# A change to a kernel

A Trainium2 kernel in raw Bass. Each change is traced through the code before it is run; then its result is given, and at the end why.

## The inputs

From the reference program:

~~~python
kernel_name = 'mk_xattn_ffn_d1_seqx_r4_ae64a7'
~~~

The reference program's inputs, by name, type and shape:

~~~text
x: float32 [4, 512, 512]
ctx_1024: float32 [4, 512, 256]
L0_xattn_in_proj_w: float32 [512, 256]
L0_xattn_conv_w: float32 [512, 1, 4]
L0_xattn_conv_b: float32 [512]
L0_xattn_x_proj_w: float32 [48, 512]
L0_xattn_dt_proj_w: float32 [512, 16]
L0_xattn_dt_proj_b: float32 [512]
L0_xattn_A_log: float32 [512, 16]
L0_xattn_D: float32 [512]
L0_ffn_factors: float32 [8, 512, 512]
L0_ffn_bias: float32 [512]
~~~

## The kernel

This version passes the check below. Parts that the changes do not touch are left out, as marked.

~~~python
from contextlib import ExitStack
import concourse.bass as bass
from concourse import mybir
ALU = mybir.AluOpType
ACT = mybir.ActivationFunctionType
F32 = mybir.dt.float32
BF16 = mybir.dt.bfloat16
P = 128
BATCH, L, DM = 4, 512, 256
DI, N, TAPS, RANK = 512, 16, 4, 16
KB = DI // P
CB = DM // P
FR = 8
PAIRS = N // 2
STEPS = BATCH * KB
EPS = 1e-5
H_RING = 8
BC_ROW = 32
BIAS_ROWS = (0, 64, 96)
WARM_UP = 32
SCALE_SLOTS = (4, 5, 6, 7)
CENTRE_SLOTS = (2, 4, 5, 6)
MEAN, VAR, NORM, TURN, EVAC, LAYER, FINAL = range(7)
RAW_STATS = {8: ((12, 5), (12, 6), (12, 7)), 9: ((13, 2), (13, 2), (13, 3)),
             10: ((13, 4), (13, 5), (13, 5)), 11: ((13, 6), (13, 7), (13, 7))}
RAW_LAYER = {8: (13, -1), 9: (13, 2), 10: (14, -1), 11: (14, 1)}
RAW_FINAL = {8: (13, 2), 9: (13, 7), 10: (14, 2), 11: (14, 5)}
RAW_BIAS = {8: (13, 1), 9: (13, 4), 10: (13, 7), 11: (14, 2)}
W_ORDER = ((2, 0), (2, 1), (2, 2), (2, 3), (3, 3), (3, 0), (3, 1), (3, 2))
W_STEP = (10, 11, 11, 12, 12, 13, 14, 15)
POLY_BELOW = 2.0 ** -7
RESET = 1e28
SLOWEST = -1e-25
TENSOR_CONV = (5, 6, 7, 8, 9)
EARLY_POOL_C = (0, 4)
EARLY_SUM_ORDER = (1, 0, 2, 3, 5, 4, 6, 7)
POOL_C = (0, 2, 4)
LAST_POOL_C = (0, 2, 3)
SUM_ORDER = (1, 0, 3, 2, 5, 4, 6, 7)
LAST_SUM_ORDER = (1, 0, 2, 4, 3, 5, 6, 7)
C_LAG = 3
TENSOR_RESIDUAL = (0, 1, 2, 6, 8)
SQ_SCALE = 3.0 ** -0.5
def build(nc, x, ctxT, w_inT, channel, x_projT, dt_wT, factors, bias, out):
    bc_dram = nc.dram_tensor("bc_scratch", (BATCH, 2 * N, L), F32, kind="Internal").ap()
    with ExitStack() as ctx:
        def sb(name, shape, dt=F32):
            return ctx.enter_context(nc.sbuf_tensor(name, shape, dt))
        def ps(name, shape):
            return ctx.enter_context(nc.psum_tensor(name, shape, F32))
        def sem(name):
            return ctx.enter_context(nc.semaphore(name))
        ident = sb("ident", [P, P])
        diag_d = sb("diag_d", [P, KB, P])
        ones = sb("ones", [P, P], BF16)
        bias_parts = sb("bias_parts", [P, DI], BF16)
        w_in = sb("w_in", [P, CB, DI])
        chan = sb("chan", [P, KB, TAPS + 2 + N])
        cw = chan[:, :, 0:TAPS]
        cb = chan[:, :, TAPS]
        dsk = chan[:, :, TAPS + 1]
        a_log = chan[:, :, TAPS + 2:]
        w_x = sb("w_x", [P, KB, 2 * N + BC_ROW])
        w_dt = sb("w_dt", [P, DI])
        a_neg = sb("a_neg", [P, KB, N])
        fsum = sb("fsum", [P, KB, DI])
        ctx_sb = sb("ctx_sb", [P, CB, L])
        x1 = sb("x1", [P, BATCH * KB * DI])
# ... lines 69 to 85 left out
        xnT = sb("xnT", [P, KB, P])
        row_b = sb("row_b", [P, DI])
        mean_w = sb("mean_w", [P, P])
        bias_row = xn
# ... lines 90 to 97 left out
        work0 = ps("work0", [P, L])
        work1 = ps("work1", [P, L])
        work2 = ps("work2", [P, L])
        w_x_landed, w_dt_landed, bias_landed, ch_landed = (
# ... lines 102 to 118 left out
        f_landed = sem("f_landed")
        f_scaled = sem("f_scaled")
        in_mm = sem("in_mm")
        tap = sem("tap")
# ... lines 123 to 135 left out
        b_landed = [sem(f"b_landed{j}") for j in range(PAIRS)]
        c_landed = [sem(f"c_landed{j}") for j in range(PAIRS)]
        d_mm, d_relu, d_abs, d_exp, d_sq, d_far, d_ln, d_poly, d_log, d_dt, d_dtu = (
            sem(f"d_{n}") for n in ("mm", "relu", "abs", "exp", "sq", "far", "ln", "poly", "log", "dt", "dtu"))
        y_init = sem("y_init")
        exp_done = sem("exp_done")
        mulb = sem("mulb")
        scanned = sem("scanned")
        mulc = sem("mulc")
        pmulc = sem("pmulc")
        summed = sem("summed")
        gated = sem("gated")
        y_turned = sem("y_turned")
        x1_added = sem("x1_added")
        t_mean, t_var, t_lnv, t_expv, t_nb, t_xn, t_turned, t_xnT, t_ffn, t_final = (
            sem(f"t_{n}") for n in ("mean", "var", "lnv", "expv", "nb", "xn", "turned", "xnT", "ffn", "final"))
        z_bn, z_aggr, z_mean, z_var, z_lnv, z_expv, z_bias, z_late, z_mm, z_final = (
            sem(f"z_{n}") for n in ("bn", "aggr", "mean", "var", "lnv", "expv", "bias", "late", "mm", "final"))
        half_gated, half_turned, half_added = (sem(f"half_{n}") for n in ("gated", "turned", "added"))
        w_turned = sem("w_turned")
        w_evac = sem("w_evac")
        mean_w_ready = sem("mean_w_ready")
        f_mean = sem("f_mean")
        f_mean_evac = sem("f_mean_evac")
        f_centred = sem("f_centred")
        row_landed = sem("row_landed")
        r_mm = sem("r_mm")
        r_bias = sem("r_bias")
        r_final = sem("r_final")
        first_stored = sem("first_stored")
        out_stored = sem("out_stored")
        def x1_block(b, k):
            return x1[:, bass.ds(b * (KB * DI) + k * DI, DI)]
        tap_diag = x1[:, (BATCH - 1) * KB * DI:].rearrange("p (k t d) -> p k t d", k=KB, t=TAPS)
        x_in = row_b
        first_banks = [work0, work1, work2, y]
        z_bank = [work2[:], work1[:], work0[:], dA[:, 0, 1, :]]
        turn_bank = [dA[:, 0, 0, :], dA[:, 1, 0, :]]
        half_cols = [slice(half * (L // 2), (half + 1) * (L // 2)) for half in range(2)]
        half_rows = [slice(half * (KB // 2), (half + 1) * (KB // 2)) for half in range(2)]
        conv_order = [(0, 1), (0, 2), (0, 3), (1, 1), (1, 2), (2, 1), (1, 3), (2, 2), (3, 1), (2, 3), (3, 2), (3, 3)]
        conv_order += [(n, i) for n in range(KB, STEPS) if n not in TENSOR_CONV for i in range(1, TAPS)]
        first_bc = dA[0:BC_ROW + 2 * N, 0, 0, :]
        first_spread = [("b", 1), ("c", 1), ("b", 2), ("c", 0), ("b", 3), ("c", 3), ("b", 4), ("c", 2), ("b", 5),
                        ("c", 5), ("b", 6), ("c", 4), ("b", 7), ("c", 6), ("c", 7), ("b", 0)]
        def conv_count(n, i=TAPS - 1):
            return conv_order.index((n, i)) + 1
        def blocks_at(part, s, at):
            early = {t: ((t + KB, 5), (t + KB, 6), (t + KB, 7), (t + KB + 1, 0), (t + KB + 1, 4),
                         (t + KB + 2, -1), (t + KB + 2, 2)) for t in range(2 * KB)}
            for t in (KB - 2, 2 * KB - 2):
                early[t] = early[t][:FINAL] + ((t + KB + 2, 3),)
            early[KB - 1] = early[KB - 1][:EVAC] + ((2 * KB, 5),) + early[KB - 1][LAYER:]
            early[2 * KB - 1] = early[2 * KB - 1][:LAYER] + ((3 * KB, 5), (3 * KB + 1, 1))
            if part <= NORM:
                early.update(RAW_STATS)
            return [t for t, parts in early.items() if parts[part] == (s, at)]
        def turned_by(s):
            return sum(at <= s for at in W_STEP)
        def w_at(s):
            return [w for w, at in zip(W_ORDER, W_STEP) if at == s]
        def rows_T(b, k):
            return x1_block(0, k) if b == 2 else acc[:, k, :]
        def on_pool(p):
            s, j = divmod(p, PAIRS)
            return j in (LAST_POOL_C if s == STEPS - 1 else EARLY_POOL_C if s < KB else POOL_C)
        def sum_order(s):
            return LAST_SUM_ORDER if s == STEPS - 1 else EARLY_SUM_ORDER if s < KB else SUM_ORDER
        def tensor_convs(n):
            return sum(m <= n for m in TENSOR_CONV)
        def wait_conv(eng, n):
            eng.wait_ge(conv, sum(m <= n for m, i in conv_order))
            if tensor_convs(n) > 0:
                eng.wait_ge(conv_evac, tensor_convs(n))
        def pool_products(p):
            return sum(on_pool(q) for q in range(p + 1))
        def dve_products(p):
            return p + 1 - pool_products(p)
        def wait_product(eng, p):
            if on_pool(p):
                eng.wait_ge(pmulc, pool_products(p))
            else:
                eng.wait_ge(mulc, dve_products(p))
        def sums_to_free(p):
            return p // PAIRS * PAIRS + sum_order(p // PAIRS).index(p % PAIRS) + 1
        def dt_bank(n):
            return y if n == 0 else work2
        def e_bank(n):
            return dA[:, 0, 0, :] if n == 0 else work2[:]
        def x1_columns(b, k):
            return x1[:, bass.ds(b * (KB * DI), KB * DI)].rearrange("p (t d) -> p t d", t=KB)[:, :, k * P:(k + 1) * P]
        block = ctx.enter_context(nc.Block())
        @block.sync
        def _(sp):
# ... lines 230 to 238 left out
            def load_x(b):
                if b > 0:
                    sp.wait_ge(x_landed, b * 16)
                sp.dma_start(x1[:, b * KB * DI:(b + 1) * KB * DI].rearrange("p (t d) -> p t d", t=KB),
                             x[b].rearrange("(t p) d -> p t d", p=P)).then_inc(x_landed, 16)
# ... lines 244 to 249 left out
            def spread_bc(b):
# ... lines 251 to 255 left out
                def spread_b(j):
                    sp.dma_start(b_rep[:, j].rearrange("p i l -> p (i l)"),
                                 rows[:, 2 * j * L:(2 * j + 2) * L].to_broadcast([P, 2 * L])
                                 ).then_inc(b_landed[j], 16)
                def spread_c(j):
                    sp.dma_start(c_rep[:, j].rearrange("p i l -> p (i l)"),
                                 rows[:, (N + 2 * j) * L:(N + 2 * j + 2) * L].to_broadcast([P, 2 * L])
                                 ).then_inc(c_landed[j], 16)
                if b == 0:
                    for kind, j in first_spread:
                        if kind == "b":
                            spread_b(j)
                        else:
                            spread_c(j)
                    return
                for j in range(PAIRS + 1):
                    if j < PAIRS:
                        sp.wait_ge(mulb, b * (KB * PAIRS) - PAIRS + j + 1)
                        spread_b(j)
                    if j > 0:
                        wait_product(sp, b * (KB * PAIRS) - PAIRS + j - 1)
                        spread_c(j - 1)
            def store(b, k):
                if b < BATCH - 2:
                    sp.wait_ge(t_final, b * KB + k + 1)
                elif b < BATCH - 1:
                    sp.wait_ge(r_final, k + 1)
                else:
                    sp.wait_ge(z_final, k + 1)
                sp.dma_start(out[bass.ds(b, 1), k * P:(k + 1) * P, :].rearrange("b p d -> (b p) d"),
                             x1_block(b, k)).then_inc(first_stored if b == 0 else out_stored, 16)
            spread_bc(0)
            for b in range(BATCH):
                if b + 2 == BATCH - 1:
                    sp.wait_ge(conv_mm, len(TENSOR_CONV))
                if b + 2 < BATCH:
                    load_x(b + 2)
                if b == 2:
                    sp.wait_ge(f_centred, KB)
                    sp.dma_start(row_b[:], bias.to_broadcast([P, DI])).then_inc(row_landed, 16)
                if b >= 2:
                    store(b - 2, KB - 1)
                if b >= 1:
                    store(b - 1, 0)
                if b + 2 < BATCH:
                    sp.wait_ge(in_mm, (b + 2) * KB)
                    sp.wait_ge(ctx_landed, (b + 1) * 16)
                    sp.dma_start(ctx_sb[:], ctxT[:, b + 2, :].rearrange("(c p) l -> p c l", p=P)
                                 ).then_inc(ctx_landed, 16)
                if b >= 1:
                    store(b - 1, 1)
                if b + 1 < BATCH:
                    spread_bc(b + 1)
                if b >= 1:
                    store(b - 1, 2)
            store(BATCH - 2, KB - 1)
            for k in range(KB):
                store(BATCH - 1, k)
            sp.wait_ge(first_stored, KB * 16)
            sp.wait_ge(out_stored, (STEPS - KB) * 16)
        @block.tensor
        def _(pe):
            def in_proj(bank, k, first=False):
                for c in range(CB):
                    if first:
                        pe.wait_ge(first_ctx_landed[c], 16)
                        pe.wait_ge(w_in_first, 16)
                    mm = pe.matmul(bank[:], w_in[:, c, k * P:(k + 1) * P], ctx_sb[:, c, :],
                                   start=(c == 0), stop=(c == CB - 1))
                mm.then_inc(in_mm, 1)
            def tensor_conv(n):
                k = n % KB
                pe.wait_ge(tap_diag_ready, KB)
                pe.wait_ge(tap, n + 1)
                if tensor_convs(n) > 1:
                    pe.wait_ge(conv_evac, tensor_convs(n) - 1)
                for i in range(TAPS):
                    mm = pe.matmul(work1[:, i:L], tap_diag[:, k, TAPS - 1 - i, :], x_in[:, 0:L - i], start=(i == 0),
                                   stop=(i == TAPS - 1))
                mm.then_inc(conv_mm, 1)
            def x_proj(b):
                for k in range(KB):
                    if b == 0:
                        pe.wait_ge(u_done, k + 1)
                    mm = pe.matmul(first_bc if b == 0 else work2[0:2 * N + BC_ROW, :], w_x[:, k, :], u[:, b % 2, k, :], start=(k == 0),
                                   stop=(k == KB - 1))
                mm.then_inc(x_mm, 1)
            def dt_proj(n):
                if n >= 2:
                    pe.wait_ge(d_dt, n)
                pe.matmul(dt_bank(n)[:], w_dt[0:BC_ROW, n % KB * P:(n % KB + 1) * P], dt_low[0:BC_ROW, :], start=True, stop=True
                          ).then_inc(d_mm, 1)
            def turn_y(s):
                b, k = divmod(s, KB)
                if s in TENSOR_RESIDUAL:
                    pe.wait_ge(x_landed, (b + 1) * 16)
                    pe.matmul(work0[:].rearrange("p (t d) -> p t d", t=KB), ident[:], x1_columns(b, k),
                              start=True, stop=False)
                    pe.wait_ge(gated, s + 1)
                    for t in range(KB):
                        mm = pe.matmul(work0[:, t * P:(t + 1) * P], yg[:, t * P:(t + 1) * P], ident[:], start=False,
                                       stop=(t == KB - 1))
                    mm.then_inc(y_turned, 1)
                    return
                pe.wait_ge(gated, s + 1)
                for t in range(KB):
                    tr = pe.transpose(work0[:, t * P:(t + 1) * P], yg[:, t * P:(t + 1) * P], ident[:])
                tr.then_inc(y_turned, 1)
            def turn_y_half(half):
                pe.wait_ge(half_gated, half + 1)
                for i in range(KB // 2):
                    t = half * (KB // 2) + i
                    tr = pe.transpose(turn_bank[half][:, i * P:(i + 1) * P], yg[:, t * P:(t + 1) * P], ident[:])
                tr.then_inc(half_turned, 1)
            def turn_xn(t):
                pe.wait_ge(t_xn, t + 1)
                if t > 0:
                    pe.wait_ge(t_final, t)
                for k in range(KB):
                    tr = pe.transpose(work1[:, k * P:(k + 1) * P], xn[:, k * P:(k + 1) * P], ident[:])
                tr.then_inc(t_turned, 1)
            def turn_w(s, w):
                b, k = w
                pe.wait_ge(x1_added, s)
                if W_ORDER.index(w) > 0:
                    pe.wait_ge(w_evac, W_ORDER.index(w))
                for t in range(KB):
                    tr = pe.transpose(work0[:, t * P:(t + 1) * P], x1_columns(b, k)[:, t, :], ident[:])
                tr.then_inc(w_turned, 1)
            def raw_layer(t):
                pe.wait_ge(w_evac, W_ORDER.index((2, KB - 1)) + 1)
                if t == 2 * KB:
                    pe.wait_ge(t_final, 2 * KB)
                else:
                    pe.wait_ge(r_final, t - 2 * KB)
                for k in range(KB):
                    mm = pe.matmul(work1[:], rows_T(2, k)[:, t % KB * P:(t % KB + 1) * P], fsum[:, k, :],
                                   start=(k == 0), stop=(k == KB - 1))
                mm.then_inc(r_mm, 1)
            def z_layer(t, ks):
                for k in ks:
                    pe.wait_ge(w_evac, W_ORDER.index((3, k)) + 1)
                    mm = pe.matmul(z_bank[t], rows_T(3, k)[:, t * P:(t + 1) * P], fsum[:, k, :],
                                   start=(k == 0), stop=(k == KB - 1))
                if KB - 1 in ks:
                    mm.then_inc(z_mm, 1)
            def factor_mean():
                pe.wait_ge(f_landed, FR * 16)
                pe.wait_ge(mean_w_ready, 1)
                pe.wait_ge(conv_evac, len(TENSOR_CONV))
                for k in range(KB):
                    mm = pe.matmul(work1[:], mean_w[:], fsum[:, k, :], start=(k == 0), stop=(k == KB - 1))
                mm.then_inc(f_mean, 1)
            def last_layer(t):
                pe.wait_ge(t_xnT, t + 1)
                for k in range(KB):
                    pe.matmul(work1[:], xnT[:, k, :], fsum[:, k, :], start=(k == 0), stop=False)
                pe.matmul(work1[:], ones[:], bias_parts[:], start=False, stop=False)
                pe.matmul(work1[:], ident[:], x1_block(t // KB, t % KB), start=False, stop=True).then_inc(t_ffn, 1)
            def state_sum(s, j):
                wait_product(pe, s * PAIRS + j)
                for i in range(2):
                    mm = pe.matmul(y[:], ident[:], h[:, (s * PAIRS + j) % H_RING, i, :], start=False,
                                   stop=(j == sum_order(s)[-1] and i == 1))
                mm.then_inc(summed, 1)
            def last_sum():
                done = dve_products(STEPS * PAIRS - 1)
                for i in range(2):
                    pe.wait_ge(mulc, done + i)
                    mm = pe.matmul(y[:], ident[:], h[:, (STEPS * PAIRS - 1) % H_RING, i, :], start=False, stop=(i == 1))
                mm.then_inc(summed, 1)
            def step(s):
                b, k = divmod(s, KB)
                nu = s + KB + 2
                new_batch = k == KB - 2 and b + 1 < BATCH
                for t in blocks_at(LAYER, s, -1):
                    last_layer(t)
                for t in [t for t in RAW_LAYER if RAW_LAYER[t] == (s, -1)]:
                    raw_layer(t)
                if s > 0:
                    if turned_by(s - 1) > 0:
                        pe.wait_ge(w_evac, turned_by(s - 1))
                    if s + KB + 1 in TENSOR_CONV:
                        pe.wait_ge(tap, s + KB + 2)
                        tensor_conv(s + KB + 1)
                    else:
                        pe.wait_ge(conv, conv_count(min(s + KB + 1, STEPS - 1)))
                    turn_y(s - 1)
                else:
                    pe.wait_ge(d_dt, 1)
                pe.matmul(y[:], diag_d[:, k, :], u[:, b % 2, k, :], start=True, stop=False).then_inc(y_init, 1)
                if s == 0:
                    tensor_conv(KB + 1)
                if s == STEPS - 1:
                    for w in w_at(s):
                        turn_w(s, w)
                for i, j in enumerate(sum_order(s)):
                    if s * PAIRS + j < STEPS * PAIRS - 1:
                        state_sum(s, j)
                    else:
                        last_sum()
                    for t in blocks_at(TURN, s, i):
                        turn_xn(t)
                    if i in (1 + k % 2, 4) and s < STEPS - 1:
                        for w in w_at(s)[i // 4:i // 4 + 1]:
                            turn_w(s, w)
                    if i == 1 and nu < STEPS:
                        pe.wait_ge(ctx_landed, nu // KB * 16)
                        if s > 0:
                            pe.wait_ge(x1_added, s)
                        else:
                            pe.wait_ge(conv, conv_count(KB))
                        in_proj(work0, nu % KB)
                    if s == KB and i == 2:
                        factor_mean()
                    if i == 2 and not new_batch and s + 2 < STEPS:
                        dt_proj(s + 2)
                    if i == 2 and new_batch:
                        pe.wait_ge(d_dt, s + 2)
                        pe.wait_ge(u_done, s + KB + 2)
                        x_proj(b + 1)
                    for t in blocks_at(LAYER, s, i):
                        last_layer(t)
                    for t in [t for t in RAW_LAYER if RAW_LAYER[t] == (s, i)]:
                        raw_layer(t)
                    if s == STEPS - 2 and i == 4:
                        pe.wait_ge(d_dt, STEPS)
                        z_layer(0, (0, 1))
                    if s == STEPS - 2 and i == 6:
                        pe.wait_ge(r_final, KB)
                        z_layer(1, (0, 1))
                    if s == STEPS - 1 and i == 1:
                        pe.wait_ge(w_evac, len(W_ORDER))
                        z_layer(2, (0, 1, 2))
                    if s == STEPS - 1 and i == 3:
                        z_layer(0, (2,))
                        z_layer(1, (2,))
                    if s == STEPS - 1 and i == 6:
                        pe.wait_ge(mulc, dve_products(STEPS * PAIRS - 2))
                        z_layer(3, (0,))
                    if i == 5 and new_batch:
# ... lines 497 to 500 left out
            for _ in range(WARM_UP):
                pe.matmul(y[:, 0:P], ones[:], ones[:], start=True, stop=True)
            for k in range(KB):
                if k == 1:
# ... lines 505 to 517 left out
            for i in range(2):
                row = BC_ROW + i
                mm = pe.matmul(dA[:, 1, i, :], ident[0:BC_ROW + 2 * N, row:row + 1].to_broadcast([BC_ROW + 2 * N, P]),
                               bc[:], start=True, stop=True)
            mm.then_inc(b_first, 1)
            in_proj(work1, 1)
            dt_proj(1)
            pe.wait_ge(diag_ready, KB)
            for s in range(STEPS):
                if s == KB + 2:
                    pe.wait_ge(f_scaled, KB)
                    pe.wait_ge(bias_split, 3)
                step(s)
# ... lines 531 to 539 left out
        def _(act):
            def conv_tap(bank, n):
                act.wait_ge(in_mm, n + 1)
                if n >= KB:
                    act.wait_ge(u_done, n - KB + 1)
                act.activation(acc[:, n % KB, :], bank[:], ACT.Identity, bias=cb[:, n % KB:n % KB + 1],
                               scale=cw[:, n % KB, TAPS - 1:TAPS]).then_inc(tap, 1)
            def x_in_copy(bank, n):
                act.wait_ge(in_mm, n + 1)
                if tensor_convs(n) > 1:
                    act.wait_ge(conv_mm, tensor_convs(n) - 1)
                act.activation(x_in[:], bank[:], ACT.Copy).then_inc(tap, 1)
            def conv_out(n):
                act.wait_ge(conv_mm, tensor_convs(n))
                act.wait_ge(u_done, n - KB + 1)
                act.activation(acc[:, n % KB, :], work1[:], ACT.Identity, bias=cb[:, n % KB:n % KB + 1]
                               ).then_inc(conv_evac, 1)
            def first_silu(k):
                act.wait_ge(conv, conv_count(k))
                act.activation(u[:, 0, k, :], acc[:, k, :], ACT.Silu).then_inc(u_done, 1)
            def silu_batch(b):
                wait_conv(act, b * KB + KB - 1)
                if b >= 2:
                    act.wait_ge(y_init, (b - 1) * KB)
                    act.wait_ge(d_dtu, (b - 1) * KB)
                act.activation(u[:, b % 2], acc[:], ACT.Silu).then_inc(u_done, KB)
            def gate_batch(b):
                act.wait_ge(g_nb, (b + 1) * KB)
                if b > 0:
                    act.wait_ge(gated, b * KB)
                for k in range(KB):
                    act.activation(gate[:, k, :], x1_block(b, k), ACT.Silu, bias=g_r[:, 2, k:k + 1],
                                   scale=g_r[:, 1, k:k + 1]).then_inc(g_done, 1)
            def minus_mean(mv, b, k, scratch, done):
                act.activation(scratch, x1_block(b, k), ACT.Copy, scale=-1.0 / DI, accum_out=mv[:, k, 0:1]
                               ).then_inc(done, 1)
            def var_sum(mv, b, k, scratch, after, n, done):
                act.wait_ge(after, n)
                act.activation(scratch, x1_block(b, k), ACT.Square, bias=mv[:, k, 0:1], accum_out=mv[:, k, 1:2]
                               ).then_inc(done, 1)
            def lnv(r, mv, ks, after, n, done, scale=1.0):
                act.wait_ge(after, n)
                act.activation(r[:, 0, ks], mv[:, ks, 1], ACT.Ln, bias=eps_col, scale=scale).then_inc(done, 1)
            def nb(r, mv, k, after, n, done):
                act.wait_ge(after, n)
                act.activation(r[:, 2, k:k + 1], mv[:, k, 0:1], ACT.Identity, scale=r[:, 1, k:k + 1]
                               ).then_inc(done, 1)
            def expv(r, ks, after, n, done):
                act.wait_ge(after, n)
                act.activation(r[:, 1, ks], r[:, 0, ks], ACT.Exp, scale=-0.5).then_inc(done, 1)
            def norm(dst, b, k, r, done):
                act.activation(dst, x1_block(b, k), ACT.Identity, bias=r[:, 2, k:k + 1],
                               scale=r[:, 1, k:k + 1]).then_inc(done, 1)
            def x_evac(b):
                act.wait_ge(x_mm, b + 1)
                if b > 0:
                    act.wait_ge(bc_stored, b * 16)
                    act.wait_ge(d_mm, b * KB)
                source = first_bc if b == 0 else work2
                act.activation(bc[BC_ROW:BC_ROW + 2 * N, :], source[BC_ROW:BC_ROW + 2 * N, :], ACT.Copy
                               ).then_inc(bc_evac, 1)
                if b > 0:
                    act.activation(dt_low[0:RANK, :], work2[0:RANK, :], ACT.Copy).then_inc(dtl_evac, 1)
            def softplus_signs(n):
                act.wait_ge(d_mm, n + 1)
                if n > 0:
                    act.wait_ge(d_dt, n)
                if n >= 2:
                    act.wait_ge(exp_done, (n - 1) * (2 * PAIRS))
                    act.wait_ge(dt_reset, n - 1)
                act.activation(dt[:, n % 2, :], dt_bank(n)[:], ACT.Relu).then_inc(d_relu, 1)
                act.wait_ge(d_relu, n)
                act.activation(dt_bank(n)[:], dt_bank(n)[:], ACT.Abs).then_inc(d_abs, 1)
            def first_abs():
                act.wait_ge(d_mm, 1)
                act.activation(q_dt[:], y[:], ACT.Abs).then_inc(d_abs, 1)
                act.wait_ge(bc_evac, 1)
                act.wait_ge(dtl_evac, 1)
            def softplus_parts(n):
                act.wait_ge(d_abs, n + 1)
                act.activation(e_bank(n), q_dt[:] if n == 0 else e_bank(n), ACT.Exp, scale=-1.0).then_inc(d_exp, 1)
                act.wait_ge(d_exp, n + 1)
                act.activation(q_dt[:], e_bank(n), ACT.Square, scale=SQ_SCALE, bias=sq_col).then_inc(d_sq, 1)
                act.activation(l_dt[:], e_bank(n), ACT.Abs, bias=below_col).then_inc(d_far, 1)
                act.wait_ge(d_far, n + 1)
                act.activation(l_dt[:], l_dt[:], ACT.Ln, bias=above_col).then_inc(d_ln, 1)
            def w_copy(w):
                act.wait_ge(w_turned, W_ORDER.index(w) + 1)
                if w[0] == 2:
                    act.wait_ge(first_stored, KB * 16)
                else:
                    act.wait_ge(u_done, STEPS)
                act.activation(rows_T(*w), work0[:], ACT.Copy).then_inc(w_evac, 1)
            def t_xn_(t):
                act.wait_ge(t_nb, t + 1)
                norm(xn[:], t // KB, t % KB, t_r, t_xn)
            def t_xnT_(t):
                act.wait_ge(t_turned, t + 1)
                if t > 0:
                    act.wait_ge(t_ffn, t)
                act.activation(xnT[:].rearrange("p k l -> p (k l)"), work1[:], ACT.Copy).then_inc(t_xnT, 1)
            def t_final_(t):
                act.wait_ge(t_ffn, t + 1)
                act.activation(x1_block(t // KB, t % KB), work1[:], ACT.Copy).then_inc(t_final, 1)
            def x1_evac(s):
                b, k = divmod(s, KB)
                act.wait_ge(y_turned, s + 1)
                act.wait_ge(g_done, (b + 1) * KB)
                act.activation(x1_columns(b, k), work0[:].rearrange("p (t d) -> p t d", t=KB), ACT.Copy
                               ).then_inc(x1_added, 1)
            def decay(s, k, j, i):
                act.activation(dA[:, j % 2, i, :], dt[:, k % 2, :], ACT.Exp,
                               scale=a_neg[:, k, 2 * j + i:2 * j + i + 1]).then_inc(exp_done, 1)
            def decays(s, k, j):
                p = s * PAIRS + j
                if p == 1:
                    act.wait_ge(mulb_first, 1)
                if p >= 2 and on_pool(p - 2):
                    act.wait_ge(scanned, p - 1)
                elif p >= 2:
                    act.wait_ge(mulc, dve_products(p - 2))
                decay(s, k, j, 0)
                decay(s, k, j, 1)
            def step(s):
                b, k = divmod(s, KB)
                nu = s + KB + 2
                is_u, is_g, is_d = nu < STEPS, b + 1 < BATCH, s + 1 < STEPS
                for j in range(PAIRS):
                    decays(s, k, j)
                    if s == KB + 1 and j in SCALE_SLOTS:
                        i = SCALE_SLOTS.index(j)
                        act.wait_ge(f_centred, i + 1)
                        act.activation(fsum[:, i, :], fsum[:, i, :], ACT.Copy, scale=FR ** -0.5).then_inc(f_scaled, 1)
                    if j == 0 and is_d:
                        softplus_signs(s + 1)
                    if j == 1 and is_d:
                        softplus_parts(s + 1)
                    if s == 0 and j == 1:
                        x_in_copy(work1, KB + 1)
                        for i in range(KB):
                            nb(g_r, g_mv, i, g_expv, 1, g_nb)
                    if s == KB and j == 7:
                        act.wait_ge(f_mean, 1)
                        act.activation(row_b[:], work1[:], ACT.Copy).then_inc(f_mean_evac, 1)
                    for t in blocks_at(FINAL, s, j):
                        t_final_(t)
                    if s == 0 and j == 5:
                        conv_out(KB + 1)
                    if j == 2 and s > 0 and s + KB + 1 in TENSOR_CONV:
                        conv_out(s + KB + 1)
                    if j == (4 if k == 0 and s > 0 else 2) and is_g:
                        act.wait_ge(x_landed, (b + 2) * 16)
                        act.wait_ge(g_nb, (b + 1) * KB)
                        minus_mean(g_mv, b + 1, k, g_scratch, g_mean)
                    if j == 3 and s - 1 in TENSOR_RESIDUAL:
                        x1_evac(s - 1)
                    if j == 3 and k == KB - 2 and b + 1 < BATCH:
                        act.preload_act_table_set("silu_and_others")
                        silu_batch(b + 1)
                        act.preload_act_table_set("natural_log_exp_and_others")
                    if j == (5 if k == 0 and s > 0 else 4 - k % 2) and is_g:
                        var_sum(g_mv, b + 1, k, g_scratch, g_mean, s + 1, g_var)
                    if j in (2 if s == STEPS - 1 else 4 if s == STEPS - 2 else 6 if s == STEPS - 3 else 5, 7):
                        for w in w_at(s)[j // 7:j // 7 + 1]:
                            w_copy(w)
                    for t in blocks_at(EVAC, s, j):
                        if is_g:
                            act.wait_ge(g_var, s + 1)
                        t_xnT_(t)
# ... lines 709 to 771 left out
        def _(dve):
            def conv_part(bank, n, i):
                if i == 1:
                    dve.wait_ge(tap, n + 1)
                else:
                    dve.wait_ge(conv, conv_count(n, i - 1))
                k = n % KB
                dve.scalar_tensor_tensor(out=acc[:, k, i:L], in0=bank[:, 0:L - i],
                                         scalar=cw[:, k, TAPS - 1 - i:TAPS - i], in1=acc[:, k, i:L],
                                         op0=ALU.mult, op1=ALU.add).then_inc(conv, 1)
            def stats(stat, b, k, done):
                dve.bn_stats(stat[:, k, :], x1_block(b, k)).then_inc(done, 1)
            def aggr(mv, stat, k, after, n, done):
                dve.wait_ge(after, n)
                dve.bn_aggr(mv[:, k, :], stat[:, k, :]).then_inc(done, 1)
            def softplus_poly(n):
                dve.wait_ge(d_sq, n + 1)
                dve.wait_ge(d_far, n + 1)
                dve.scalar_tensor_tensor(out=e_bank(n), in0=q_dt[:], scalar=13.0 / 16.0, in1=e_bank(n),
                                         op0=ALU.add, op1=ALU.mult).then_inc(d_poly, 1)
            def softplus_sum(n):
                dve.wait_ge(d_ln, n + 1)
                dve.wait_ge(d_poly, n + 1)
                dve.tensor_tensor(l_dt[:] if n == 0 else e_bank(n), e_bank(n), l_dt[:], ALU.min).then_inc(d_log, 1)
                dve.wait_ge(d_log, n + 1)
                if n == 0:
                    dve.scalar_tensor_tensor(out=dt[:, 0, :], in0=y[:], scalar=0.0, in1=l_dt[:], op0=ALU.max,
                                             op1=ALU.add).then_inc(d_dt, 1)
                    return
                dve.tensor_tensor(dt[:, n % 2, :], dt_bank(n)[:], dt[:, n % 2, :], ALU.add).then_inc(d_dt, 1)
            def raw_final(t):
                dve.wait_ge(r_mm, t - 2 * KB + 1)
                dve.wait_ge(r_bias, t - 2 * KB + 1)
                dve.wait_ge(t_expv, t + 1)
                dve.scalar_tensor_tensor(out=x1_block(2, t % KB), in0=work1[:], scalar=t_r[:, 1, t % KB:t % KB + 1],
                                         in1=x1_block(2, t % KB), op0=ALU.mult, op1=ALU.add).then_inc(r_final, 1)
            def scan(s, j):
                dve.wait_ge(exp_done, (s * PAIRS + j) * 2 + 2)
                if s * PAIRS + j == 0:
                    dve.wait_ge(mulb_first, 1)
                else:
                    dve.wait_ge(mulb, s * PAIRS + j + 1)
                pair = h[:, (s * PAIRS + j) % H_RING].rearrange("p i l -> p (i l)")
                decay = dA[:, j % 2].rearrange("p i l -> p (i l)")
                dve.tensor_tensor_scan(pair if on_pool(s * PAIRS + j) else decay, decay, pair, 0.0, ALU.mult, ALU.add
                                       ).then_inc(scanned, 1)
            def times_c(b, s, j):
                dve.wait_ge(scanned, s * PAIRS + j + 1)
                dve.wait_ge(c_landed[j], (b + 1) * 16)
                dve.tensor_tensor(h[:, (s * PAIRS + j) % H_RING], dA[:, j % 2], c_rep[:, j], ALU.mult
                                  ).then_inc(mulc, 1)
            def gate_y(s):
                dve.wait_ge(summed, (s + 1) * PAIRS)
                dve.wait_ge(g_done, s + 1)
                if s > 0:
                    dve.wait_ge(y_turned, s)
                dve.tensor_tensor(yg[:], y[:], gate[:, s % KB, :], ALU.mult).then_inc(gated, 1)
            def last_times_c():
                p = STEPS * PAIRS - 1
                dve.wait_ge(scanned, p + 1)
                dve.wait_ge(c_landed[PAIRS - 1], BATCH * 16)
                for i in range(2):
                    dve.tensor_tensor(h[:, p % H_RING, i, :], dA[:, (PAIRS - 1) % 2, i, :], c_rep[:, PAIRS - 1, i, :],
                                      ALU.mult).then_inc(mulc, 1)
            def gate_half(half):
                cols = half_cols[half]
                dve.wait_ge(summed, STEPS * PAIRS)
                dve.wait_ge(g_done, BATCH * KB)
                dve.wait_ge(y_turned, STEPS - 1)
                dve.tensor_tensor(yg[:, cols], y[:, cols], gate[:, KB - 1, cols], ALU.mult).then_inc(half_gated, 1)
            def add_half(half):
                columns = x1_columns(BATCH - 1, KB - 1)[:, half_rows[half], :]
                dve.wait_ge(half_turned, half + 1)
                dve.tensor_tensor(columns, turn_bank[half][:, 0:L // 2].rearrange("p (t d) -> p t d", t=KB // 2), columns,
                                  ALU.add).then_inc(half_added, 1)
            def add_x1(s):
                b, k = divmod(s, KB)
                dve.wait_ge(y_turned, s + 1)
                dve.wait_ge(g_done, (b + 1) * KB)
                dve.tensor_tensor(x1_columns(b, k), work0[:].rearrange("p (t d) -> p t d", t=KB),
                                  x1_columns(b, k), ALU.add).then_inc(x1_added, 1)
            def step(s):
                b, k = divmod(s, KB)
# ... lines 855 to 894 left out
            for k in range(KB):
                dve.tensor_scalar(diag_d[:, k, :], ident[:], dsk[:, k:k + 1], None, ALU.mult).then_inc(diag_ready, 1)
            dve.wait_ge(x_mm, 1)
            dve.tensor_copy(dt_low[0:RANK, :], first_bc[0:RANK, :]).then_inc(dtl_evac, 1)
# ... lines 899 to 928 left out
            for t in range(KB):
# ... lines 930 to 932 left out
                dve.scalar_tensor_tensor(out=x1_block(BATCH - 1, t), in0=z_bank[t], scalar=t_r[:, 1, t:t + 1],
                                         in1=u[:, 0, t, :], op0=ALU.mult, op1=ALU.add).then_inc(z_final, 1)
        @block.gpsimd
        def _(pool):
            def dt_times_u(n, k):
                pool.wait_ge(d_dt, n + 1)
                pool.wait_ge(u_done, n + 1)
                pool.tensor_tensor(dtu[:, k % 2, :], dt[:, k % 2, :], u[:, n // KB % 2, k, :], ALU.mult).then_inc(d_dtu, 1)
                pool.wait_ge(d_dtu, n + 1)
                pool.memset(dt[:, k % 2, 0:1], RESET).then_inc(dt_reset, 1)
            def times_c(p):
                pool.wait_ge(scanned, p + 1)
                pool.wait_ge(c_landed[p % PAIRS], (p // (KB * PAIRS) + 1) * 16)
                pool.tensor_tensor(h[:, p % H_RING], h[:, p % H_RING], c_rep[:, p % PAIRS], ALU.mult
                                   ).then_inc(pmulc, 1)
            def times_b(b, s, k, j):
                pool.wait_ge(b_landed[j], (b + 1) * 16)
                if s * PAIRS + j >= H_RING:
                    pool.wait_ge(summed, sums_to_free(s * PAIRS + j - H_RING))
                pool.tensor_tensor(h[:, (s * PAIRS + j) % H_RING], b_rep[:, j],
                                   dtu[:, k % 2, :].unsqueeze(1).to_broadcast([P, 2, L]), ALU.mult
                                   ).then_inc(mulb, 2 if s == 0 and j == 1 else 1)
            def split_bias(i, part):
                rows = slice(BIAS_ROWS[i], P)
                if part == 0:
                    if i == 0:
                        pool.wait_ge(bias_landed, 16 * len(BIAS_ROWS))
                    else:
                        pool.wait_ge(bias_rest, i)
                    pool.tensor_copy(bias_parts[rows, :], bias_row[rows, :]).then_inc(bias_split, 1)
                else:
                    pool.wait_ge(bias_split, i)
                    pool.tensor_tensor(bias_row[rows, :], bias_row[rows, :], bias_parts[rows, :], ALU.subtract
                                      ).then_inc(bias_rest, 1)
            def load_factor(r):
                src = factors[r]
                whole = fsum[:].rearrange("p k e -> p (k e)")
                if r == 0:
                    pool.dma_start(whole, src).then_inc(f_landed, 16)
                else:
                    pool.wait_ge(f_landed, r * 16)
                    pool.dma_start(whole, src, accum_op=ALU.add).then_inc(f_landed, 16)
            def centre(k):
                pool.wait_ge(f_mean_evac, 1)
                pool.tensor_tensor(fsum[:, k, :], fsum[:, k, :], row_b[:], ALU.subtract).then_inc(f_centred, 1)
            def late_column(half):
                cols = half_cols[half]
                pool.wait_ge(half_gated, half + 1)
                pool.wait_ge(w_evac, W_ORDER.index((3, KB - 1)) + 1)
                pool.tensor_tensor(acc[:, KB - 1, cols], acc[:, KB - 1, cols], yg[:, cols], ALU.add
                                   ).then_inc(z_late, 1)
            def raw_bias(t):
                pool.wait_ge(t_var, t + 1)
                pool.wait_ge(w_turned, W_ORDER.index((2, KB - 1)) + 1)
                pool.wait_ge(row_landed, 16)
                pool.tensor_tensor(x1_block(2, t % KB), x1_block(2, t % KB), row_b[:], ALU.add).then_inc(r_bias, 1)
            def with_bias(cols):
                pool.wait_ge(row_landed, 16)
                rows = x1[:, (BATCH - 1) * KB * DI:].rearrange("p (t d) -> p t d", t=KB)
                pool.tensor_tensor(u[:, 0, :, cols], rows[:, :, cols],
                                   row_b[:, cols].unsqueeze(1).to_broadcast([P, KB, cols.stop - cols.start]), ALU.add
                                   ).then_inc(z_bias, 1)
            def step(s):
                b, k = divmod(s, KB)
                for j in range(PAIRS):
                    p = s * PAIRS + j
                    if j % 4 == 1 and s + j // 4 > 0 and 2 * s + j // 4 < FR:
                        load_factor(2 * s + j // 4)
                    if s == KB + 1 and j in CENTRE_SLOTS:
                        centre(CENTRE_SLOTS.index(j))
                    for t in [t for t in RAW_BIAS if RAW_BIAS[t] == (s, j)]:
                        raw_bias(t)
                    if p > 0:
                        times_b(b, s, k, j)
                    if p >= C_LAG and on_pool(p - C_LAG):
                        times_c(p - C_LAG)
                if s + 1 < STEPS:
                    dt_times_u(s + 1, (k + 1) % KB)
            pool.memset(ident[:], 0.0).then_inc(ident_zero, 1)
            pool.wait_ge(ident_zero, 1)
            pool.affine_select(out=ident[:], in_=ident[:], compare_op=ALU.not_equal, fill=1.0, base=0,
                               pattern=[[-1, P]], channel_multiplier=1).then_inc(ident_ready, 1)
            pool.wait_ge(ident_ready, 1)
            pool.wait_ge(ch_landed, 16)
            for k in range(KB):
                pool.tensor_tensor(tap_diag[:, k], ident[:].unsqueeze(1).to_broadcast([P, TAPS, P]),
                                   cw[:, k, :].unsqueeze(2).to_broadcast([P, TAPS, P]), ALU.mult).then_inc(tap_diag_ready, 1)
            pool.wait_ge(x_landed, 16)
            load_factor(0)
            for i in range(2 * len(BIAS_ROWS) - 1):
                split_bias((i + 1) // 2, i % 2)
            pool.wait_ge(bias_split, len(BIAS_ROWS))
            for s in range(STEPS):
                pool.wait_ge(d_dtu, s + 1)
                step(s)
# ... lines 1028 to 1037 left out
def kernel(**inputs):
# ... lines 1039 to 1046 left out
    arrays = {
# ... lines 1048 to 1053 left out
        "dt_wT": np.concatenate([a["L0_xattn_dt_proj_w"].T, a["L0_xattn_dt_proj_b"][None]]),
        "factors": a["L0_ffn_factors"].reshape(FR, KB, P, DI).transpose(0, 2, 1, 3).reshape(FR, P, KB * DI),
        "bias": a["L0_ffn_bias"].reshape(1, DI),
    }
    arrays = {n: np.ascontiguousarray(v) for n, v in arrays.items()}
    nc = bacc.Bacc("TRN2", target_bir_lowering=False, num_devices=1)
    args = [nc.dram_tensor(n, v.shape, mybir.dt.from_np(v.dtype), kind="ExternalInput").ap()
            for n, v in arrays.items()]
    out = nc.dram_tensor("out", (BATCH, L, DI), F32, kind="ExternalOutput").ap()
    build(nc, *args, out)
    r = run_bass_kernel_spmd(nc, [arrays], core_ids=[0])
    return r.results[0]["out"]
~~~

## The check

Each version is built for the chip and then run in the instruction-level simulator with its race detector on. The run must end, and the outputs must be finite and agree with the reference within bounds. A version can fail by a data race, a semaphore race, a deadlock, NaN or inf, wrong values, a read of memory that it has not written, or a refusal by the build. The simulator fills memory that was never written with NaN and refuses most reads of bytes that still belong to an earlier tile.

## Change 1, to the kernel above

~~~diff
--- before.py
+++ after.py
@@ -18,8 +18,9 @@
 BC_ROW = 32
 BIAS_ROWS = (0, 64, 96)
 WARM_UP = 32
-SCALE_SLOTS = (4, 5, 6, 7)
-CENTRE_SLOTS = (2, 4, 5, 6)
+SCALE_SLOTS = (1, 2, 6, 7)
+CENTRE_SLOTS = (4, 6)
+TENSOR_CENTRE = 2
 MEAN, VAR, NORM, TURN, EVAC, LAYER, FINAL = range(7)
 RAW_STATS = {8: ((12, 5), (12, 6), (12, 7)), 9: ((13, 2), (13, 2), (13, 3)),
              10: ((13, 4), (13, 5), (13, 5)), 11: ((13, 6), (13, 7), (13, 7))}
@@ -35,8 +36,10 @@
 EARLY_POOL_C = (0, 4)
 EARLY_SUM_ORDER = (1, 0, 2, 3, 5, 4, 6, 7)
 POOL_C = (0, 2, 4)
+MIDDLE_POOL_C = (0, 2, 4, 5)
 LAST_POOL_C = (0, 2, 3)
 SUM_ORDER = (1, 0, 3, 2, 5, 4, 6, 7)
+MIDDLE_SUM_ORDER = (1, 0, 3, 2, 4, 6, 5, 7)
 LAST_SUM_ORDER = (1, 0, 2, 4, 3, 5, 6, 7)
 C_LAG = 3
 TENSOR_RESIDUAL = (0, 1, 2, 6, 8)
@@ -158,6 +161,7 @@
         f_mean = sem("f_mean")
         f_mean_evac = sem("f_mean_evac")
         f_centred = sem("f_centred")
+        f_summed = sem("f_summed")
         row_landed = sem("row_landed")
         r_mm = sem("r_mm")
         r_bias = sem("r_bias")
@@ -186,6 +190,7 @@
             for t in (KB - 2, 2 * KB - 2):
                 early[t] = early[t][:FINAL] + ((t + KB + 2, 3),)
             early[KB - 1] = early[KB - 1][:EVAC] + ((2 * KB, 5),) + early[KB - 1][LAYER:]
+            early[0] = early[0][:TURN] + ((KB + 1, 2),) + early[0][EVAC:]
             early[2 * KB - 1] = early[2 * KB - 1][:LAYER] + ((3 * KB, 5), (3 * KB + 1, 1))
             if part <= NORM:
                 early.update(RAW_STATS)
@@ -198,9 +203,9 @@
             return x1_block(0, k) if b == 2 else acc[:, k, :]
         def on_pool(p):
             s, j = divmod(p, PAIRS)
-            return j in (LAST_POOL_C if s == STEPS - 1 else EARLY_POOL_C if s < KB else POOL_C)
+            return j in (LAST_POOL_C if s == STEPS - 1 else EARLY_POOL_C if s < KB else MIDDLE_POOL_C if s == KB + 1 else POOL_C)
         def sum_order(s):
-            return LAST_SUM_ORDER if s == STEPS - 1 else EARLY_SUM_ORDER if s < KB else SUM_ORDER
+            return LAST_SUM_ORDER if s == STEPS - 1 else EARLY_SUM_ORDER if s < KB else MIDDLE_SUM_ORDER if s == KB + 1 else SUM_ORDER
         def tensor_convs(n):
             return sum(m <= n for m in TENSOR_CONV)
         def wait_conv(eng, n):
@@ -291,7 +296,8 @@
                 if b + 2 < BATCH:
                     load_x(b + 2)
                 if b == 2:
-                    sp.wait_ge(f_centred, KB)
+                    sp.wait_ge(f_summed, TENSOR_CENTRE)
+                    sp.wait_ge(f_centred, KB - TENSOR_CENTRE)
                     sp.dma_start(row_b[:], bias.to_broadcast([P, DI])).then_inc(row_landed, 16)
                 if b >= 2:
                     store(b - 2, KB - 1)
@@ -371,6 +377,8 @@
                 pe.wait_ge(t_xn, t + 1)
                 if t > 0:
                     pe.wait_ge(t_final, t)
+                else:
+                    pe.wait_ge(f_scaled, TENSOR_CENTRE)
                 for k in range(KB):
                     tr = pe.transpose(work1[:, k * P:(k + 1) * P], xn[:, k * P:(k + 1) * P], ident[:])
                 tr.then_inc(t_turned, 1)
@@ -406,6 +414,12 @@
                 for k in range(KB):
                     mm = pe.matmul(work1[:], mean_w[:], fsum[:, k, :], start=(k == 0), stop=(k == KB - 1))
                 mm.then_inc(f_mean, 1)
+            def factor_centre(k):
+                pe.wait_ge(f_mean_evac, 1)
+                if k > 0:
+                    pe.wait_ge(f_scaled, k)
+                pe.matmul(work1[:], ident[:], fsum[:, k, :], start=True, stop=False)
+                pe.matmul(work1[:], ident[:], row_b[:], start=False, stop=True).then_inc(f_summed, 1)
             def last_layer(t):
                 pe.wait_ge(t_xnT, t + 1)
                 for k in range(KB):
@@ -459,6 +473,8 @@
                     if i in (1 + k % 2, 4) and s < STEPS - 1:
                         for w in w_at(s)[i // 4:i // 4 + 1]:
                             turn_w(s, w)
+                    if s == KB + 1 and i < TENSOR_CENTRE:
+                        factor_centre(i)
                     if i == 1 and nu < STEPS:
                         pe.wait_ge(ctx_landed, nu // KB * 16)
                         if s > 0:
@@ -668,8 +684,11 @@
                     decays(s, k, j)
                     if s == KB + 1 and j in SCALE_SLOTS:
                         i = SCALE_SLOTS.index(j)
-                        act.wait_ge(f_centred, i + 1)
-                        act.activation(fsum[:, i, :], fsum[:, i, :], ACT.Copy, scale=FR ** -0.5).then_inc(f_scaled, 1)
+                        if i < TENSOR_CENTRE:
+                            act.wait_ge(f_summed, i + 1)
+                        else:
+                            act.wait_ge(f_centred, i + 1 - TENSOR_CENTRE)
+                        act.activation(fsum[:, i, :], work1[:] if i < TENSOR_CENTRE else fsum[:, i, :], ACT.Copy, scale=FR ** -0.5).then_inc(f_scaled, 1)
                     if j == 0 and is_d:
                         softplus_signs(s + 1)
                     if j == 1 and is_d:
@@ -680,7 +699,7 @@
                             nb(g_r, g_mv, i, g_expv, 1, g_nb)
                     if s == KB and j == 7:
                         act.wait_ge(f_mean, 1)
-                        act.activation(row_b[:], work1[:], ACT.Copy).then_inc(f_mean_evac, 1)
+                        act.activation(row_b[:], work1[:], ACT.Copy, scale=-1.0).then_inc(f_mean_evac, 1)
                     for t in blocks_at(FINAL, s, j):
                         t_final_(t)
                     if s == 0 and j == 5:
@@ -974,7 +993,7 @@
                     pool.dma_start(whole, src, accum_op=ALU.add).then_inc(f_landed, 16)
             def centre(k):
                 pool.wait_ge(f_mean_evac, 1)
-                pool.tensor_tensor(fsum[:, k, :], fsum[:, k, :], row_b[:], ALU.subtract).then_inc(f_centred, 1)
+                pool.tensor_tensor(fsum[:, k, :], fsum[:, k, :], row_b[:], ALU.add).then_inc(f_centred, 1)
             def late_column(half):
                 cols = half_cols[half]
                 pool.wait_ge(half_gated, half + 1)
@@ -999,7 +1018,7 @@
                     if j % 4 == 1 and s + j // 4 > 0 and 2 * s + j // 4 < FR:
                         load_factor(2 * s + j // 4)
                     if s == KB + 1 and j in CENTRE_SLOTS:
-                        centre(CENTRE_SLOTS.index(j))
+                        centre(TENSOR_CENTRE + CENTRE_SLOTS.index(j))
                     for t in [t for t in RAW_BIAS if RAW_BIAS[t] == (s, j)]:
                         raw_bias(t)
                     if p > 0:
~~~

### Trace

1. Inventory, in diff order.
- Constants: `SCALE_SLOTS` becomes (1,2,6,7), `CENTRE_SLOTS` (4,6), and `TENSOR_CENTRE` = 2 is added.
- `MIDDLE_POOL_C` and `MIDDLE_SUM_ORDER` apply at step 5 only, touching `h`, `mulc`, `pmulc` and `summed` counts.
- New semaphore `f_summed`.
- `early[0]` TURN moves from (5,0) to (5,2).
- SP's load of `row_b` waits `f_summed` 2 and `f_centred` 2.
- `turn_xn(0)` waits `f_scaled` 2 (bank `work1`).
- New PE `factor_centre(k)` at step 5, i=0,1: `work1`, `fsum`, `row_b`.
- ACT scaling reads `work1` for i=0,1.
- ACT stores `row_b` negated.
- Pool `centre` adds, and handles k=2,3.

2. Values. `row_b` = -mean by `scale=-1.0`. For k=0,1, PE forms ident.T @ `fsum[:, k, :]` plus ident.T @ `row_b`, which is fsum - mean, and ACT multiplies by FR**-0.5. For k=2,3, Pool adds `row_b`: the same sum, scaled in place. Does another reader expect the positive mean? `raw_bias` and `with_bias` wait `row_landed`, thus after the bias load. `x_in` aliases `row_b`, but `tensor_conv(9)` at step 4 is its last printed PE reader, and `factor_mean` follows with `conv_evac` 5. No printed reader sees the wrong sign.

3. Operands. The output of `factor_centre` is [128,512] fp32, one 2 KiB bank. Moving operands are SBUF fp32, with ident stationary. `start=True` then `start=False` over the same bank and all quadrants: per the Trainium skill's PSUM page, the first clears and overwrites, the second accumulates. ACT may read PSUM. Pool still touches only SBUF. All legal.

4. `work1` lifetime.
- `factor_mean` (step 4, i=2) writes it, ACT reads it at (4,7) and raises `f_mean_evac`. `factor_centre(0)` waits `f_mean_evac` 1: closed.
- PE raises `f_summed` to 1 on the second matmul; ACT (5, j=1) waits 1, reads `work1`, writes `fsum[:,0]`, and raises `f_scaled` to 1.
- `factor_centre(1)` waits `f_scaled` 1; ACT (5, j=2) waits `f_summed` 2, and `f_scaled` becomes 2.
- `turn_xn(0)` at i=2 waits `f_scaled` 2 before overwriting `work1`.
Are other writers of `work1` active? `tensor_conv(s+5)` at s=5 would be 10, not in TENSOR_CONV. The next writer is `last_layer(0)` at (6,-1), after `t_xnT` 1. No collision found.

5. `fsum` and `row_b`. ACT overwrites `fsum[:,0]` only after `f_summed` 1. The first matmul, which reads `fsum`, completes before the second, since the TensorE page of the Trainium skill states matmuls complete in program order. Pool writes `fsum[:,2]` after `f_mean_evac`, itself after `f_mean`, so the mean's reads are over. ACT at j=6 waits `f_centred` 1, and j=7 waits 2, matching k=2,3. `f_landed` 128 was awaited on PE in `factor_mean`. SP overwrites `row_b` after two PE and two Pool readers, all counted. All four `f_scaled` increments come from ACT in order, and step 6 awaits 4.

6. Deadlock around ACT j=1? ACT runs `decays(5,1,1)` (p=41) before the wait on `f_summed` 1. PE reaches `factor_centre(0)` after `state_sum(5,1)`, since `MIDDLE_SUM_ORDER[0]` = 1. Product 41 is DVE's: `scan` needs `exp_done` 84, raised by those decays, and `mulb` 42. Pool's `times_b(41)` needs `summed` for p=33: 32+0+1 = 33, step 4's first sum. No printed cycle.
The wait now precedes `softplus_parts(6)`. If DVE queued `softplus_poly(6)` (waits `d_sq` 7) before `times_c(5,1)`, this would lock. The DVE `step` is left out, so that order is not decidable. PE before it also needs `conv` for n=10 and `gated` 5; the printed part shows neither to depend on ACT work behind this wait.

7. ACT j=2. `decays` for p=42 waits `scanned` 41. Then `f_summed` 2 needs PE i=1: `state_sum(5,0)`, product 40 on Pool. Pool issues `times_c(40)` in slot j=3, after `times_b(43)`, which needs `summed` for p=35: order index 2, hence 35. Already reached in step 4. `centre(2)` now sits at slot 4, behind it, so it does not delay product 40. `factor_centre(1)` needs `f_scaled` 1 from ACT j=1. The chain terminates.

8. PE i=2: `state_sum(5,3)` needs decay p=43 (ACT j=3), and ACT has passed j=2 by then. `turn_xn(0)` follows. ACT's `t_xnT_(0)` stays at (5,4) and waits `t_turned` 1, which needs only product 43 and `f_scaled` 2. Block 1's mean, variance and normalisation slots, (5,5) to (5,7), are behind that ACT wait, so `xn` is not overwritten early.

9. ACT j=6 and j=7. `f_centred` 1 comes from Pool slot 4, after `times_c(40)`. `f_centred` 2 comes from slot 6, after `times_b(45)` (summed 37) and `times_c(42)` (scanned 43). None needs ACT work past j=6.

10. p=45 moves to Pool. `scan` writes `h` slot 5 rather than `dA[:,1]`. `decays` for p=47 waits `scanned` 46 through `on_pool(45)`. Pool issues `times_c(45)` in step 6, slot 0, behind `dt_times_u(6)` and `times_b(48)`. `times_b(48)` needs `summed` for p=40: index 1, 40+1+1 = 42, below the 47th sum, which uses product 45. `dt_times_u(6)` needs `d_dt` 7, and no printed line ties that to sum 47; its exact DVE position is left out.
PE order is 1,0,3,2,4,6,5,7: each index once, 7 last, so `stop` is right. Slot 5 is refilled by `times_b(53)` after `summed` 40+6+1 = 47, exactly the sum of j=5. For j=6, index 5 gives 46.

11. Counts. `dve_products` and `pool_products` sum over `on_pool`, so one more Pool product shifts both consistently: p=46 onward has `mulc` one lower. `spread_c` waits concern steps 3, 7 and 11 through `wait_product`. The DVE branch choosing `times_c` is left out; `scan` itself already uses `on_pool`.

12. Weighing. Riskiest new access is the second PE write of `work1`, closed by `pe.wait_ge(f_scaled, k)`, with `pe.wait_ge(f_scaled, TENSOR_CENTRE)` closing the transpose after it. The remaining uncertainty is a queue cycle through the unprinted DVE step around ACT's earlier wait. No printed line produces a fault, so a pass is the forecast.

Verdict before the run: it passes the check (chance of passing: 86 in 100).

### Result

The version passed the check. It also gave the right result on a Trainium2 chip.

## Why change 1 passed

A near version deadlocked:

~~~text
DeadlockException: Deadlock detected!
simulate(): machine quiescent with 14 timeline(s) still parked — deadlock:
  Core 0: ACT waits for PE, PE waits for ACT.
  Core 0: ACT is stuck at I-1572 (Activation, kernel.py:691): f_summed (Sem210) is 1 and must be >= 2. PE I-571 (Matmult, kernel.py:422) would add 1, but comes 4 instructions after I-566, where PE is stuck.
  Core 0: PE is stuck at I-566 (Matmult, kernel.py:329): x1_added (Sem180) is 4 and must be >= 5. ACT I-1728 (Activation, kernel.py:664) would add 1, but comes 96 instructions after I-1572, where ACT is stuck; 10 more instructions would add to it.
[cut]
~~~

From that version to this one:

~~~diff
--- before.py
+++ after.py
@@ -474,4 +474,6 @@
                         for w in w_at(s)[i // 4:i // 4 + 1]:
                             turn_w(s, w)
+                    if s == KB + 1 and i < TENSOR_CENTRE:
+                        factor_centre(i)
                     if i == 1 and nu < STEPS:
                         pe.wait_ge(ctx_landed, nu // KB * 16)
@@ -483,6 +485,4 @@
                     if s == KB and i == 2:
                         factor_mean()
-                    if s == KB + 1 and i < TENSOR_CENTRE:
-                        factor_centre(i)
                     if i == 2 and not new_batch and s + 2 < STEPS:
                         dt_proj(s + 2)
~~~

The easiest break is PE's order inside step 5, i=1. ACT at slot j=2 runs `act.wait_ge(f_summed, i + 1)` with i=1, so it needs 2, and the second increment comes from `factor_centre(1)`. In the same i=1 trip PE meets `pe.wait_ge(x1_added, s)`, which needs 5, before `in_proj(work0, nu % KB)`.

In the passing version `if s == KB + 1 and i < TENSOR_CENTRE:` stands before that block, so PE gives `f_summed` 2 without first needing `x1_added` 5.

The near version had it after `in_proj`. Its message shows the cycle: ACT holds at `f_summed` 1, and PE I-566 holds at `x1_added` 4, with the needed I-571 four instructions behind.

The message names ACT I-1728 as an adder, yet 4 is not in `TENSOR_RESIDUAL`, so the fifth increment is `add_x1(4)` on DVE, one of the "10 more". Likely DVE reaches it only after scans that need decays behind ACT's blocked slot; that DVE order is left out. The deciding rule is from the code and the message: on in-order queues, an increment must not sit behind a wait that depends on work queued behind its own waiter's wait.

The trace in hindsight. The forecast was right, but no step tested the deciding order; steps 6 and 7 traced the ACT–PE handshake without the `x1_added` wait. Step 8 is false in "needs only product 43 and `f_scaled` 2": `turn_xn(0)` at i=2 also waits `t_xn` 1 and follows the i=1 `in_proj`, whose waits are `ctx_landed` 32 (nu=11) and `x1_added` 5. Step 12 names the `work1` rewrite as riskiest and leaves a queue cycle open. The result settles that doubt, and those on `softplus_poly(6)` in step 6 and `dt_times_u(6)` in step 10. Steps 6, 10 and 11 rested partly on the left-out DVE `step`.

To carry over. When a change adds a handshake between two in-order engine queues, list every wait that the producing engine meets before the new increment, those in the same loop trip included, and check that none depends on work queued behind the consumer's wait.
